# Half-batch pipelining of the last batch's normalisation and transposes at the attention-to-second-FFN boundary, with the last head's output products regrouped

A Trainium2 kernel in raw Bass, reviewed for correctness before it was run.

## The reference

~~~python
import numpy as np
import jax
import jax.numpy as jnp
def _softmax(x, axis=-1):
    return jax.nn.softmax(x, axis=axis)
def _gelu(x):
    return jax.nn.gelu(x, approximate=True)
def _silu(x):
    return jax.nn.silu(x)
def _sigmoid(x):
    return jax.nn.sigmoid(x)
def _layernorm(x, axis=-1, eps=1e-05):
    m = jnp.mean(x, axis=axis, keepdims=True)
    v = jnp.var(x, axis=axis, keepdims=True)
    return (x - m) / jnp.sqrt(v + eps)
def _scatter_add(tgt, idx, src, axis=0):
    return tgt.at[idx].add(src)
def _segment_sum(src, seg, n):
    return jax.ops.segment_sum(src, seg, n)
kernel_name = 'mk_macaron_d1_jaxref_r8_1e36f4'
def setup_inputs(seed: int=0):
    np.random.seed(seed)
    _w = jnp.asarray
    def _L0_attn_setup():
        import jax, jax.numpy as jnp
        import numpy as np
        from math import sqrt
        DIM, RANK, NHEADS = (128, 64, 16)
        B, T = (2, 256)
        key = jax.random.key(seed)
        kx, kq, kk, kv = jax.random.split(key, 4)
        QK_a = sqrt(6.0 / (RANK + DIM))
        VO_a = sqrt(6.0 / (NHEADS * DIM + DIM))
        x = jax.random.normal(kx, (B, T, DIM), dtype=jnp.float32)
        Q = jax.random.uniform(kq, (NHEADS, RANK, DIM), jnp.float32, -QK_a, QK_a)
        K = jax.random.uniform(kk, (NHEADS, RANK, DIM), jnp.float32, -QK_a, QK_a)
        VO = jax.random.uniform(kv, (NHEADS, DIM, DIM), jnp.float32, -VO_a, VO_a)
        return {'x': x, 'Q': Q, 'K': K, 'VO': VO}
    _L0_attn_in = _L0_attn_setup()
    def _L0_ffn_setup():
        import jax, jax.numpy as jnp
        import numpy as np
        GROUP = 16
        EPS = 1e-05
        def _dequant(q, scale):
            w = q.astype(jnp.float32) / 7.5 - 1.0
            return w * jnp.repeat(scale, GROUP, axis=1)
        def _qlora_linear(x, q, scale, bias, la, lb):
            w = _dequant(q, scale)
            base = jnp.einsum('btd,od->bto', x, w) + bias
            lora = jnp.einsum('btr,or->bto', jnp.einsum('btd,rd->btr', x, la), lb)
            return base + lora
        def _layernorm(x, g, b):
            mu = jnp.mean(x, axis=-1, keepdims=True)
            var = jnp.mean(jnp.square(x - mu), axis=-1, keepdims=True)
            return (x - mu) * jax.lax.rsqrt(var + EPS) * g + b
        key = jax.random.key(seed)
        ks = jax.random.split(key, 6)
        D, R, B, T = (128, 32, 8, 512)
        x = jax.random.normal(ks[0], (B, T, D), dtype=jnp.float32)
        qweights = jax.random.randint(ks[1], (6, D, D), 0, 16, dtype=jnp.int32)
        scales = jax.random.uniform(ks[2], (6, D, D // GROUP), dtype=jnp.float32)
        biases = jax.random.normal(ks[3], (6, D), dtype=jnp.float32) * 0.02
        lora_a = jax.random.normal(ks[4], (6, R, D), dtype=jnp.float32) * 0.02
        lora_b = jax.random.normal(ks[5], (6, D, R), dtype=jnp.float32) * 0.02
        ln_gamma = jnp.ones((3, D), dtype=jnp.float32)
        ln_beta = jnp.zeros((3, D), dtype=jnp.float32)
        return {'x': x, 'qweights': qweights, 'scales': scales, 'biases': biases, 'lora_a': lora_a, 'lora_b': lora_b, 'ln_gamma': ln_gamma, 'ln_beta': ln_beta}
    _L0_ffn_in = _L0_ffn_setup()
    _d = {'L0_attn_x': _L0_attn_in['x'], 'L0_attn_Q': _L0_attn_in['Q'], 'L0_attn_K': _L0_attn_in['K'], 'L0_attn_VO': _L0_attn_in['VO'], 'L0_ffn_qweights': _L0_ffn_in['qweights'], 'L0_ffn_scales': _L0_ffn_in['scales'], 'L0_ffn_biases': _L0_ffn_in['biases'], 'L0_ffn_lora_a': _L0_ffn_in['lora_a'], 'L0_ffn_lora_b': _L0_ffn_in['lora_b'], 'L0_ffn_ln_gamma': _L0_ffn_in['ln_gamma'], 'L0_ffn_ln_beta': _L0_ffn_in['ln_beta']}
    _x0 = _d['L0_attn_x']
    _d['L0_attn_x'] = jax.random.normal(jax.random.fold_in(jax.random.key(seed), 1), (8, 512, 128), dtype=_x0.dtype)
    del _x0
    return _d
def reference(L0_attn_x, L0_attn_Q, L0_attn_K, L0_attn_VO, L0_ffn_qweights, L0_ffn_scales, L0_ffn_biases, L0_ffn_lora_a, L0_ffn_lora_b, L0_ffn_ln_gamma, L0_ffn_ln_beta):
    def _L0_attn_ref(x, Q, K, VO):
        import jax, jax.numpy as jnp
        import numpy as np
        from math import sqrt
        DIM, RANK, NHEADS = (128, 64, 16)
        B, T = (2, 256)
        dim = x.shape[-1]
        xq = jnp.einsum('btd,hrd->bthr', x, Q)
        xk = jnp.einsum('bud,hrd->buhr', x, K)
        scores = jnp.einsum('bthr,buhr->bthu', xq, xk) / sqrt(dim)
        attn = jax.nn.softmax(scores, axis=3)
        return jnp.einsum('bthu,bud,hde->bte', attn, x, VO)
    def _L0_ffn_ref(x, qweights, scales, biases, lora_a, lora_b, ln_gamma, ln_beta):
        import jax, jax.numpy as jnp
        import numpy as np
        GROUP = 16
        EPS = 1e-05
        def _dequant(q, scale):
            w = q.astype(jnp.float32) / 7.5 - 1.0
            return w * jnp.repeat(scale, GROUP, axis=1)
        def _qlora_linear(x, q, scale, bias, la, lb):
            w = _dequant(q, scale)
            base = jnp.einsum('btd,od->bto', x, w) + bias
            lora = jnp.einsum('btr,or->bto', jnp.einsum('btd,rd->btr', x, la), lb)
            return base + lora
        def _layernorm(x, g, b):
            mu = jnp.mean(x, axis=-1, keepdims=True)
            var = jnp.mean(jnp.square(x - mu), axis=-1, keepdims=True)
            return (x - mu) * jax.lax.rsqrt(var + EPS) * g + b
        h = x
        for blk in range(3):
            i0, i1 = (2 * blk, 2 * blk + 1)
            y = _qlora_linear(h, qweights[i0], scales[i0], biases[i0], lora_a[i0], lora_b[i0])
            y = _layernorm(y, ln_gamma[blk], ln_beta[blk])
            y = jax.nn.gelu(y, approximate=False)
            y = _qlora_linear(y, qweights[i1], scales[i1], biases[i1], lora_a[i1], lora_b[i1])
            h = y + h
        return h
    x = L0_attn_x
    x = x + 0.5 * _L0_ffn_ref(_layernorm(x, axis=-1), L0_ffn_qweights, L0_ffn_scales, L0_ffn_biases, L0_ffn_lora_a, L0_ffn_lora_b, L0_ffn_ln_gamma, L0_ffn_ln_beta)
    x = x + _L0_attn_ref(_layernorm(x, axis=-1), L0_attn_Q, L0_attn_K, L0_attn_VO)
    x = x + 0.5 * _L0_ffn_ref(_layernorm(x, axis=-1), L0_ffn_qweights, L0_ffn_scales, L0_ffn_biases, L0_ffn_lora_a, L0_ffn_lora_b, L0_ffn_ln_gamma, L0_ffn_ln_beta)
    return x
_drawn_inputs = setup_inputs
def setup_inputs(seed=0):
    import zlib
    import numpy as np
    out = dict(_drawn_inputs(seed))
    spreads = {'L0_ffn_ln_gamma': (1.0, 0.2), 'L0_ffn_ln_beta': (0.0, 0.1)}
    factors = {'L0_ffn_biases': 4.573, 'L0_ffn_lora_a': 5.124, 'L0_ffn_lora_b': 5.261}
    for name, (base, spread) in spreads.items():
        noise = np.random.default_rng([zlib.crc32(name.encode()), seed]).standard_normal(out[name].shape)
        drawn = base * np.exp(spread * noise) if base else spread * noise
        out[name] = jnp.asarray(drawn.astype(out[name].dtype))
    for name, factor in factors.items():
        out[name] = (out[name] * factor).astype(out[name].dtype)
    return out
~~~

## The kernel before

This version passed the check below.

Parts that the change does not touch are left out, as marked.

~~~python
import concourse.bass as bass
from concourse import mybir
from contextlib import ExitStack
F32 = mybir.dt.float32
F16 = mybir.dt.float16
BF16 = mybir.dt.bfloat16
I32 = mybir.dt.int32
ALU = mybir.AluOpType
ACT = mybir.ActivationFunctionType
AX = mybir.AxisListType
def macaron(nc, x_d, q_d, k_d, vo_d, qw_d, sc_d, bias_d, la_d, lb_d, gam_d, bet_d, out_d):
    B, T, D = x_d.shape
    H = vo_d.shape[0]
    R = q_d.shape[1] // H
    NL = qw_d.shape[1]
    NB = NL // 2
    G = sc_d.shape[0]
    LR = la_d.shape[0]
    TT = T // 128
    NT = B * TT
    SG = B // 2
    NH = B * H
    RW = D + 1
    UNITS = B // 2
    STEPS = NB * UNITS
    NTOP = 3
    LN_EPS = 1e-5
    MAGIC = float(0x5F3759DF)
    EXPONENT = 0x7F800000
    ONE_BITS2 = float(254 << 23)
    QK_TOP = 2.0 ** -4
    VO_CLAMP = 2.0 ** 14
    ROOT, MIDDLE = 0.6123724579811096, 2.041241407394409
    ctx = ExitStack()
    with ctx:
        def sb(name, shape, dt=F32):
            return ctx.enter_context(nc.sbuf_tensor(name, shape, dt))
        def sem(name):
            return ctx.enter_context(nc.semaphore(name))
# ... lines 40 to 97 left out
        RING = 4
# ... lines 99 to 104 left out
        M_ROW = slice(R, R + 32)
# ... lines 106 to 112 left out
        ps = ctx.enter_context(nc.psum_tensor("ps", [128, 8, 512], F32))
        BANKS = [[5, 4, 0, 1, 2, 3, 6, 7], [0, 1, 2, 3, 5, 4, 6, 7]]
# ... lines 115 to 211 left out
        HPB = H
        SLOTS = range(2, NH)
        PARTS = 6
# ... lines 215 to 227 left out
        AHEAD = {"attn": {n: attn_slots(n) for n in range(1, B)}, "ffn": {m: ffn_slots(m) for m in range(B - 1)}}
        MEANS = sorted((AHEAD[kind][b]["means"][0], kind, b) for kind in AHEAD for b in AHEAD[kind])
        def nth_mean(kind, b):
            return [key[1:] for key in MEANS].index((kind, b)) + 1
        def late_at(k, kind, what):
            return [(b, part) for b, slots in AHEAD[kind].items() for part, at_slot in enumerate(slots[what])
                    if at_slot == k]
        def half_tiles(b, h):
            return slice(b * TT + 2 * h, b * TT + 2 * h + 2)
        def half_cols(h):
# ... lines 238 to 240 left out
        V_IN = [0, 4, 6]
        A_IN = [1, 2, 3, 5, 7]
        def wait_xhat0(eng, b):
            if b in V_IN:
                eng.wait_ge(xhat_v, V_IN.index(b) + 1)
            else:
                eng.wait_ge(xhat_a, A_IN.index(b) + 1)
        def wait_attn_xhat(eng, n, h):
            if n == 0 and h == 0:
                eng.wait_ge(xhat_v, len(V_IN) + 1)
            else:
                eng.wait_ge(xat_a, 2 * n + h)
# ... lines 253 to 331 left out
        def _(pool):
# ... lines 333 to 402 left out
            def clear_heads(part):
                pool.wait_ge(rstd_ready, part + 5)
                if part == 0:
                    pool.memset(head_ops[64:128, :, 3, :], 0.0).then_inc(prep_p, 1)
                else:
                    pool.memset(head_ops[64:65, 2 * part - 2:2 * part, 3, :], 1.0).then_inc(prep_p, 1)
                pool.wait_ge(prep_p, 6 + part)
            def middle_norm():
                summed, plain, tiles = slice(2 * TT, 3 * TT), slice(3 * TT, 4 * TT), slice(2 * TT, 4 * TT)
                v, y, r, u = var[:, tiles], rstd[:, tiles], rs_t[:, tiles], rs_u[:, tiles]
                pool.wait_ge(sums_done, 2)
# ... lines 414 to 425 left out
            pool.wait_ge(w_first_in, 16 * (G + 1))
            scale_weights(wt[:, 0:2, :], slice(0, 2)).then_inc(first_scaled, 1)
            middle_norm()
            pool.wait_ge(w_rest_in, 16 * (G + 1))
            scale_weights(w_rest[:, :, :], slice(2, NL)).then_inc(rest_scaled, 1)
            for i in range(STEPS):
                newton(0, i)
                if i == 1:
                    pool.wait_ge(a_in, 16 * 4)
                if i in (1, 2, 3):
                    for h in range(0 if i == 1 else 4 * i, 4 * i + 4, 2):
                        fold_last(h)
                if i in (4, 5, 6):
                    clear_heads(i - 4)
                if i in (9, 10):
                    weight_low(i - 9)
            pool.wait_ge(xhat_v, len(V_IN) + 1)
            vo_low(0)
            vo_low(1)
# ... lines 445 to 454 left out
            def p_low(k, a):
                pool.wait_ge(phi_done, 2 * k + (a + 1))
                rows = slice(2 * a, 2 * a + 2)
                pool.tensor_tensor(p_lo[:, k % 2, rows, :], p32[:, k % 2, rows, :], p_hi[:, k % 2, rows, :],
                                   ALU.subtract).then_inc(plo_done, 1)
# ... lines 460 to 462 left out
                pool.wait_ge(o_scaled, k + 1)
                b = k // HPB
                rows = x[:, b * TT:(b + 1) * TT, :]
                pool.tensor_tensor(rows, rows, o_sb[:, k % 2, :, :], ALU.add).then_inc(x_added, 1)
            def late(k):
                for kind in ("attn", "ffn"):
                    for b, part in late_at(k, kind, "newton"):
                        late_newton(kind, b, part)
                for n, h in late_at(k, "attn", "low"):
                    xn_low(n, h)
            def slot(k):
                if k >= 3:
                    add_out(k - 3)
                for a in range(2):
                    if k >= 2:
                        pool.wait_ge(av_half, 2 * (k - 2) + (a + 1))
                    p_low(k, a)
                late(k)
            for k in range(NH):
                slot(k)
            add_out(NH - 3)
            newton(1, 0)
            for i in range(1, STEPS):
                newton(1, i)
        @block.scalar
        def _(act):
            act.dma_start(bias[:, :], bias_d).then_inc(bias_in, 16)
            act.dma_start(la[:, :, :], la_d).then_inc(lora_in, 16)
            act.dma_start(lb[:, :, :], lb_d).then_inc(lora_in, 16)
            act.dma_start(qw[:, 0:2, :], qw_d[:, 0:2, :]).then_inc(w_first_in, 16)
            for g in range(G // 2):
                load_scales(act, g, slice(0, 2), w_first_in)
            act.wait_ge(consts, 2)
            nc.scalar.activation(gelu_warm[:, :], mean_mat[:, 0:1], ACT.Gelu)
            nc.scalar.activation(ident_b[:, :], ident[:, :], ACT.Copy).then_inc(prep_a, 1)
            def pre(b):
                act.wait_ge(pre_t, b + 1)
                nc.scalar.activation(hT[:, b, :], bank[0][b], ACT.Copy).then_inc(h0_ready, 1)
            def pre_half(b, h, src):
                act.wait_ge(pre_t, 3 * B if b == B - 1 else B + 2 * b + h + 1)
                dst = hT[:, b, half_cols(h)].rearrange("p (a t) -> p a t", a=2)
                nc.scalar.activation(dst, src, ACT.Copy).then_inc(h0_ready, 1)
            def apply_half(b, h, done):
                for t in range(b * TT + 2 * h, b * TT + 2 * h + 2):
                    ins = nc.scalar.activation(xhat[:, t, :], x[:, t, :], ACT.Identity, scale=rstd[:, t:t + 1],
                                               bias=shift[:, t:t + 1])
                ins.then_inc(done, 1)
            def norm_apply(b):
                for t in range(b * TT, (b + 1) * TT):
                    ins = nc.scalar.activation(xhat[:, t, :], x[:, t, :], ACT.Identity, scale=rstd[:, t:t + 1],
                                               bias=shift[:, t:t + 1])
                ins.then_inc(xhat_a, 1)
            def squares(f, i, halves=(0, 1)):
                for c, b in [unit_batches(i)[c] for c in halves]:
                    act.wait_ge(lin1_done, at(f, i, c))
                    for t in range(TT):
                        cols = slice(t * D, (t + 1) * D)
                        ins = nc.scalar.activation(work_b[:, b, cols], bank[f][b][:, cols], ACT.Square,
                                                   accum_out=sumsq[:, i % UNITS, c * TT + t:c * TT + t + 1])
                    ins.then_inc(sq_ready, 1)
            def gelu(f, i, halves=(0, 1)):
                n = i // UNITS
                for c, b in [unit_batches(i)[c] for c in halves]:
                    act.wait_ge(z_turned, at(f, i, c))
                    nc.scalar.activation(work_a[:, b, :], bank[f][b], ACT.Gelu, scale=gam[:, n:n + 1],
                                         bias=bet[:, n:n + 1]).then_inc(gl_ready, 1)
            def weight_halves(i):
                if i in (8, 9):
                    n = i - 8
                    act.wait_ge(w_scaled, n + 1)
                    nc.scalar.activation(w_hi[:, n, :], qk32[:, n, :], ACT.Copy).then_inc(prep_a, 1)
                if i in (10, 11):
                    h = i - 10
                    heads = slice(h * H // 2, (h + 1) * H // 2)
                    act.wait_ge(w_scaled, 3 + h)
                    nc.scalar.activation(vo_hi[:, heads, 0:D], vo32[:, heads, :], ACT.Copy).then_inc(prep_a, 1)
                if i == 11:
                    nc.scalar.activation(vo_hi[:, :, D:D + 1].rearrange("p h a -> p (h a)"),
                                         ident[:, D - 1:D].to_broadcast([128, H]), ACT.Identity,
                                         scale=inv2[:, 2:3]).then_inc(prep_a, 1)
            def halves_tokens(b, h):
                wait_attn_xhat(act, b, h)
                tiles = half_tiles(b, h)
                nc.scalar.activation(xn_hi[:, tiles, 0:D - 1], xhat[:, tiles, 0:D - 1], ACT.Copy).then_inc(xnh_ready, 1)
            def halves_turned(b, h, src):
                act.wait_ge(xn_t, 2 if b == 0 else 2 * b + h + 1)
                dst = xt_hi[:, b, half_cols(h)].rearrange("p (a t) -> p a t", a=2)
                nc.scalar.activation(dst, src, ACT.Copy).then_inc(xth_ready, 1)
            def input_sums(b):
                act.wait_ge(x_in[b], 16)
                for t in range(TT):
                    cols = slice(t * D, (t + 1) * D)
                    ins = nc.scalar.activation(work_b[:, b, cols], x[:, b * TT + t, :], ACT.Identity, scale=1.0 / D,
                                               accum_out=mv[:, b * TT + t, 0:1])
                ins.then_inc(sums_done, 1)
                act.wait_ge(sums_done, 1)
                for t in range(TT):
                    cols = slice(t * D, (t + 1) * D)
                    ins = nc.scalar.activation(work_b[:, b, cols], x[:, b * TT + t, :], ACT.Square, scale=-1.0,
                                               bias=mv[:, b * TT + t, 0:1], accum_out=mv[:, b * TT + t, 1:2])
                ins.then_inc(sums_done, 1)
# ... lines 564 to 573 left out
            act.wait_ge(moments_ready, 1)
            norm_apply(1)
            bias_rows_copied()
            pre(0)
# ... lines 578 to 580 left out
            act.wait_ge(middle_ready, 1)
            norm_apply(2)
            norm_apply(3)
            pre(2)
            act.wait_ge(moments_ready, 2)
            norm_apply(5)
            pre(3)
            pre(4)
            squares(0, 1)
            pre(5)
            norm_apply(7)
            act.wait_ge(gb_in, 32)
            gelu(0, 0)
# ... lines 594 to 724 left out
        def _(dve):
# ... lines 726 to 777 left out
            def norm_sigmas(tiles):
                rsqrt(tiles)
                nc.vector.scalar_tensor_tensor(shift[:, tiles], mv[:, tiles, 0], -1.0, rstd[:, tiles], ALU.mult,
                                               ALU.mult).then_inc(moments_ready, 1)
            def norm_apply(tiles):
                for t in range(tiles.start, tiles.stop):
                    ins = nc.vector.tensor_scalar(xhat[:, t, :], x[:, t, :], mv[:, t, 0:1], rstd[:, t:t + 1],
                                                  ALU.subtract, ALU.mult)
                ins.then_inc(xhat_v, 1)
            def batch_tiles(b, count=1):
                return slice(b * TT, (b + count) * TT)
            def late_means(b):
# ... lines 790 to 857 left out
            def split(b, h, src):
                dve.wait_ge(xth_ready, 2 if b == 0 else 2 * b + h + 1)
                lo, hi = [t[:, b, half_cols(h)].rearrange("p (a t) -> p a t", a=2) for t in (xt_lo, xt_hi)]
                nc.vector.tensor_tensor(lo, src, hi, ALU.subtract).then_inc(xsplit_done, 1)
# ... lines 862 to 930 left out
            def reduce_max(pair, t):
                dve.wait_ge(max_mm, 4 * pair + t + 1)
                nc.vector.tensor_reduce(mcol[:, pair % 2, :, t, 0], max_ps[pair == 1][t % 2], AX.X, ALU.max,
                                        negate=True).then_inc(max_red, 1)
            def row_max(k):
                pair, ring = k // 2, k % 4
# ... lines 937 to 944 left out
            def y_low(k):
                dve.wait_ge(yh_ready, k + 1)
                nc.vector.tensor_tensor(y_lo[:, :], y_ps, y_hi[:, :], ALU.subtract).then_inc(yl_ready, 1)
            def scale_out(k):
                if k >= 1:
# ... lines 950 to 957 left out
                nc.vector.tensor_tensor(o_sb[:, k % 2, :, :].rearrange("p (a b) d -> p a b d", a=2),
                                        o_ps[:, :, :, 0:D], scale, ALU.mult).then_inc(o_scaled, 1)
            def scale_add(k):
                dve.wait_ge(o_scaled, k)
                dve.wait_ge(o_done, k + 1)
                link(dve, nc.vector.reciprocal(rinv[:, :].rearrange("p (a b) -> p a b", a=2), o_ps[:, :, :, D]))
                dve.wait_ge(x_added, NH - 2)
                for t in range(TT):
                    row = x[:, (k // HPB) * TT + t, :]
                    ins = nc.vector.scalar_tensor_tensor(row, o_ps[:, t // 2, t % 2, 0:D], rinv[:, t:t + 1], row,
                                                         ALU.mult, ALU.add)
                ins.then_inc(o_scaled, 1)
            def late(k):
                for n, h in late_at(k, "attn", "stats"):
                    dve.wait_ge(x1_ready, n + 1)
                    norm_stats(half_tiles(n, h))
                for n, part in late_at(k, "attn", "means"):
                    late_means(n)
                for n, h in late_at(k, "attn", "turn"):
                    split(n, h, late_ps)
                for m, h in late_at(k, "ffn", "stats"):
                    dve.wait_ge(x_added, HPB * (m + 1))
                    norm_stats(half_tiles(m, h))
                for m, part in late_at(k, "ffn", "means"):
                    late_means(m)
# ... lines 983 to 985 left out
            def slot(k):
# ... lines 987 to 1001 left out
                if k + ahead < NH:
# ... lines 1003 to 1005 left out
                    if k % 2 == 0:
                        k_low(pair, buf)
                    else:
                        q_low(pair, buf)
            k_low(0, 0)
            q_low(0, 0)
            for t in range(TT):
                reduce_max(0, t)
            row_max(0)
            k_low(1, 1)
            reduce_max(1, 0)
            row_max(1)
            reduce_max(1, 1)
            q_low(1, 1)
            reduce_max(1, 2)
            pair_free(2, 0)
            k_low(2, 0)
            reduce_max(1, 3)
            row_max(2)
            q_low(2, 0)
            reduce_max(2, 0)
            y_low(0)
            reduce_max(2, 1)
            pair_free(3, 1)
            k_low(3, 1)
            row_max(3)
            reduce_max(2, 2)
            scale_out(0)
            reduce_max(2, 3)
            y_low(1)
            late(1)
            q_low(3, 1)
            for k in SLOTS:
                slot(k)
            z_scaled(1, 0)
            scale_add(NH - 1)
            dve.wait_ge(o_scaled, NH)
            norm_stats(batch_tiles(B - 1))
            norm_means(batch_tiles(B - 1))
            z_scaled(1, 1)
            norm_sigmas(batch_tiles(B - 1))
            dve.wait_ge(moments_ready, 4)
            norm_apply(batch_tiles(B - 1))
            seed(1, 2)
            def add_bias(i):
                for c, b in unit_batches(i):
                    dve.wait_ge(lin1_done, at(1, i, c))
                    nc.vector.tensor_scalar(hT[:, b, :], hT[:, b, :], bias[:, NL - 1:NL], None,
                                            ALU.add).then_inc(h_biased, 1)
            def step(i):
                for c in range(2):
                    if i < STEPS - UNITS:
                        step_h(1, i, c)
                    else:
                        step_x(1, i, c)
            for i in range(3, STEPS - 1):
                step(i - 3)
                seed(1, i)
                z_scaled(1, i - 1)
                if i >= STEPS - UNITS:
                    add_bias(i)
            z_scaled(1, STEPS - 2)
            seed(1, STEPS - 1)
            add_bias(STEPS - 1)
            step(STEPS - 4)
            z_scaled(1, STEPS - 1)
            for i in range(STEPS - 3, STEPS - 1):
                step(i)
            step_x(1, STEPS - 1, 0)
            for h in range(2):
                rows = half_tiles(B - 1, h)
                dve.wait_ge(end_half, h + 1)
                nc.vector.scalar_tensor_tensor(x[:, rows, :], half_of(bank[1][2 + h], 0), 0.5, x[:, rows, :], ALU.mult,
                                               ALU.add).then_inc(x_half, 1)
        @block.tensor
        def _(pe):
            def keep_warm(count):
                for n in range(count):
                    nc.tensor.matmul(warm_ps, mean_mat[:, :], mean_mat[:, :], start=True, stop=True)
            pe.wait_ge(consts, 1)
            keep_warm(9)
            pe.wait_ge(bias_in, 16)
            nc.tensor.matmul(bmean_ps, mean_mat[:, :], bias[:, :], start=True, stop=True).then_inc(bmean_done, 1)
            keep_warm(2)
            pe.wait_ge(consts, 2)
            pe.wait_ge(bias_split, 1)
            pe.wait_ge(prep_a, 1)
            for n in range(NB + 1):
                ins = nc.tensor.matmul(brow_ps[:, n * D:(n + 1) * D], bias_parts[:, n, :], ident_b[:, :],
                                       start=True, stop=True)
            ins.then_inc(bias_turned, 1)
            pe.wait_ge(lora_in, 32)
            for n in range(2):
                ins = nc.tensor.matmul(lora_first[:, n * D:(n + 1) * D], la[:, n, :], lb[:, n, :], start=True, stop=True)
            ins.then_inc(prep_pe, 1)
            for n in range(2, NL):
                ins = nc.tensor.matmul(lora_rest[:, (n - 2) * D:(n - 1) * D], la[:, n, :], lb[:, n, :],
                                       start=True, stop=True)
            ins.then_inc(prep_pe, 1)
            keep_warm(13)
# ... lines 1106 to 1113 left out
            def x_tile(b):
                return lambda t: xhat[:, b * TT + t, :]
            def pre(b):
                wait_xhat0(pe, b)
                turn(bank[0][b], x_tile(b), pre_t)
            def lin1(f, i, halves=(0, 1)):
                n = i // UNITS
                for c, b in [unit_batches(i)[c] for c in halves]:
                    if n == 0:
                        pe.wait_ge(h0_ready, B + 2 * b + 2 if f else b + 1)
                    else:
                        pe.wait_ge(h_ready, (f * (NB - 1) + n - 1) * B + b + 1)
                    row = bias_rows[:, n, :].rearrange("p (a d) -> p a d", a=1).to_broadcast([128, TT, D])
                    nc.tensor.matmul(bank[f][b].rearrange("p (t d) -> p t d", d=D), ones_b[:, :], row,
                                     start=True, stop=False)
                    for t in range(TT):
                        ins = nc.tensor.matmul(bank[f][b][:, t * D:(t + 1) * D], hT[:, b, t * 128:(t + 1) * 128],
                                               wt[:, 2 * n, :], start=False, stop=(t == TT - 1))
                    ins.then_inc(lin1_done, 1)
            def turn_z(f, i, halves=(0, 1)):
                for c, b in [unit_batches(i)[c] for c in halves]:
                    pe.wait_ge(z_full, at(f, i, c))
                    for t in range(TT):
                        cols = slice(t * 128, (t + 1) * 128)
                        ins = nc.tensor.transpose(bank[f][b][:, cols], work_b[:, b, cols], ident[:, :])
                    ins.then_inc(z_turned, 1)
            def turn_tops(i):
# ... lines 1141 to 1143 left out
            def spread_tops(i):
                pe.wait_ge(top_ready, 1)
                pe.wait_ge(z_full, at(0, i, 0))
                nc.tensor.matmul(top_cols, mean_mat[0:NTOP, :], top_diag[:, 0:NTOP], start=True,
                                 stop=True).then_inc(top_spread, 1)
            def lin2(f, i, halves=(0, 1)):
                n = i // UNITS
                for c, b in [unit_batches(i)[c] for c in halves]:
                    pe.wait_ge(gl_ready, at(f, i, c))
                    if n < NB - 1:
                        nc.tensor.matmul(bank[f][b], wt[:, 2 * n + 1, :], work_a[:, b, :], start=True,
                                         stop=True).then_inc(lin2_done, 1)
                        continue
                    if f == 1:
                        pe.wait_ge(h_biased, b + 1)
                    for t in range(TT):
                        cols = slice(t * 128, (t + 1) * 128)
                        nc.tensor.matmul(bank[f][b][:, cols], hT[:, b, cols], ident[:, :], is_transpose=True,
                                         start=(t == 0), stop=False)
                    if f == 0:
                        row = bias_rows[:, NB, :].rearrange("p (a d) -> p a d", a=1).to_broadcast([128, TT, D])
                        nc.tensor.matmul(bank[f][b].rearrange("p (t d) -> p t d", d=D), ones_b[:, :], row,
                                         start=False, stop=False)
                    for t in range(TT):
                        cols = slice(t * 128, (t + 1) * 128)
                        ins = nc.tensor.matmul(bank[f][b][:, cols], work_a[:, b, cols], wt[:, 2 * n + 1, :],
                                               start=False, stop=(t == TT - 1))
                    ins.then_inc(lin2_done, 1)
            pre(0)
# ... lines 1173 to 1189 left out
            pre(7)
            lin2(0, 0)
            lin1(0, 3)
            turn_z(0, 1)
            for i in range(4, STEPS):
# ... lines 1195 to 1197 left out
                if i == STEPS - 1:
                    lin2(0, STEPS - 4, [0])
                    turn_z(0, STEPS - 3)
                    lin2(0, STEPS - 4, [1])
                    break
                lin2(0, i - 3, [0])
                if i == 6:
                    turn_tops(i - 2)
                if i == 7:
                    spread_tops(i - 2)
                lin2(0, i - 3, [1])
                if i == 6:
                    pe.wait_ge(top_ready, 1)
                if i == 7:
                    pe.wait_ge(pow_ready, 1)
                turn_z(0, i - 2)
            lin2(0, STEPS - 3, [0])
            turn_z(0, STEPS - 2)
            lin2(0, STEPS - 3, [1])
            lin2(0, STEPS - 2, [0])
            for h in range(2):
                wait_attn_xhat(pe, 0, h)
                turn_half(half_of(bank[0][0], h), x_tile(0), h, xn_t)
            lin2(0, STEPS - 2, [1])
            def project(dst, which, col, batch, done):
                hi = w_hi[:, which, bass.ds(col, 128)]
                lo = w_lo[:, which, bass.ds(col, 128)]
                xh = xt_hi[:, bass.ds(batch, 1), :].rearrange("p a t -> p (a t)")
                xl = xt_lo[:, bass.ds(batch, 1), :].rearrange("p a t -> p (a t)")
                nc.tensor.matmul(dst, hi, xh, start=True, stop=False)
                nc.tensor.matmul(dst, hi, xl, start=False, stop=False)
                nc.tensor.matmul(dst, lo, xh, start=False, stop=True).then_inc(done, 1)
            def maxima(pair, t):
                buf = pair % 2
                for e in range(2):
                    half = slice(64 * e, 64 * e + 64)
                    ins = nc.tensor.matmul(max_ps[pair == 1][t % 2][:, e, :], pair_ops[half, buf, 0, t * 128:(t + 1) * 128],
                                           pair_ops[half, buf, 2, :], start=True, stop=True)
                ins.then_inc(max_mm, 1)
            def scores(k, ring, a):
                for u in (2 * a, 2 * a + 1):
                    keys = slice(u * 128, (u + 1) * 128)
                    nc.tensor.matmul(s_ps[a][:, u % 2, :], k1[:, ring, keys], q1[:, ring, :], start=True, stop=False)
                    ins = nc.tensor.matmul(s_ps[a][:, u % 2, :], k2[:, ring, keys], q2[:, ring, :],
                                           start=False, stop=True)
                ins.then_inc(s_done, 1)
            def weigh(k, u):
                row = (k // HPB) * TT + u
                nc.tensor.matmul(y_ps, xn_hi[:, row, :], p_hi[:, k % 2, u, :], start=(u == 0), stop=False)
                nc.tensor.matmul(y_ps, xn_lo[:, row, :], p_hi[:, k % 2, u, :], start=False, stop=False)
                ins = nc.tensor.matmul(y_ps, xn_hi[:, row, :], p_lo[:, k % 2, u, :], start=False, stop=(u == TT - 1))
                if u % 2 == 1:
                    ins.then_inc(av_half, 1)
            def outputs(k):
                vh, vl = vo_hi[:, k % HPB, 0:RW], vo_lo[:, k % HPB, :]
                pe.wait_ge(yh_ready, k + 1)
                if k >= 1:
                    pe.wait_ge(o_scaled, k)
                pe.wait_ge(*late_reader[0])
                for t in range(TT):
                    cols = slice(t * 128, (t + 1) * 128)
                    o = o_ps[:, t // 2, t % 2, :]
                    nc.tensor.matmul(o, y_hi[:, cols], vh, start=True, stop=False)
                    nc.tensor.matmul(o[:, 0:D], y_hi[:, cols], vl, start=False, stop=False)
                    if t == 0:
                        pe.wait_ge(yl_ready, k + 1)
                    ins = nc.tensor.matmul(o, y_lo[:, cols], vh, start=False, stop=True)
                ins.then_inc(o_done, 1)
            def project_k(pair):
                batch = 2 * pair // HPB
                if 2 * pair % HPB == 0:
                    pe.wait_ge(xsplit_done, 2 * batch + 2)
                if pair in (1, 2):
                    pe.wait_ge(kl_ready, pair)
                elif pair:
                    pe.wait_ge(ql_ready, pair)
                project(pj_ps, 1, (2 * pair % HPB) * R, batch, k_proj)
            def project_q(pair):
                if pair == 1:
                    pe.wait_ge(ql_ready, 1)
                elif pair:
                    pe.wait_ge(kl_ready, pair + 1)
                project(q_ps[pair], 0, (2 * pair % HPB) * R, 2 * pair // HPB, q_proj)
            late_reader = [(x1_ready, B)]
            def late_turn(k, src, h, done, sem_read, count):
                pe.wait_ge(*late_reader[0])
                if k >= 1:
                    pe.wait_ge(o_scaled, k)
                turn_half(late_ps, src, h, done)
                late_reader[0] = (sem_read, count)
            def late(k):
                for n, h in late_at(k, "attn", "turn"):
                    wait_attn_xhat(pe, n, h)
                    late_turn(k, x_tile(n), h, xn_t, xsplit_done, 2 * n + h + 1)
                for m, h in late_at(k, "ffn", "turn"):
                    pe.wait_ge(xff_a, 2 * m + h + 1)
                    late_turn(k, x_tile(m), h, pre_t, h0_ready, B + 2 * m + h + 1)
            def head_ready(k):
                ring = k % 4
                pe.wait_ge(m_ready, k + 1)
                pe.wait_ge(spread_done[ring // 2][ring % 2], 80 * (k // 4 + 1))
            def pair_ready(pair):
                pe.wait_ge(qh_ready, pair + 1)
                pe.wait_ge(kh_ready, pair + 1)
            def slot(k):
                if k < NH - 1:
                    head_ready(k + 1)
                    for a in range(2):
                        if k + 3 < NH:
                            pe.wait_ge(max_red, 2 * k + (7 + a))
                        else:
                            pe.wait_ge(exp_done, 2 * k + (1 + a))
                        scores(k + 1, (k + 1) % 4, a)
# ... lines 1311 to 1331 left out
                if k + 6 - k % 2 < NH:
                    if k % 2 == 0:
                        project_k((k + 6) // 2)
                    else:
                        project_q((k + 5) // 2)
                late(k)
# ... lines 1338 to 1349 left out
            maxima(0, 1)
            lin2(0, STEPS - 1, [0])
            pe.wait_ge(max_red, 1)
            maxima(0, 2)
# ... lines 1354 to 1356 left out
            project_q(1)
            lin2(0, STEPS - 1, [1])
            pair_ready(1)
            pe.wait_ge(half_out, 2)
# ... lines 1361 to 1384 left out
            pair_ready(2)
            pe.wait_ge(exp_done, 3)
            maxima(2, 0)
            weigh(0, 3)
            pe.wait_ge(exp_done, 4)
            maxima(2, 1)
            project_k(3)
            head_ready(2)
            pe.wait_ge(max_red, 9)
            scores(2, 2, 0)
            pe.wait_ge(yl_ready, 1)
            pe.wait_ge(plo_done, 3)
            weigh(1, 0)
            pe.wait_ge(prep_p, 12)
            pe.wait_ge(prep_a, 6)
            outputs(0)
            pe.wait_ge(max_red, 10)
            scores(2, 2, 1)
            pe.wait_ge(exp_done, 5)
            maxima(2, 2)
            weigh(1, 1)
            pe.wait_ge(plo_done, 4)
            weigh(1, 2)
            pe.wait_ge(exp_done, 6)
            maxima(2, 3)
            weigh(1, 3)
            project_q(3)
            for k in SLOTS:
                if k == NH - 1:
                    pe.wait_ge(exp_done, 2 * NH)
                slot(k)
            lin1(1, 2, [0])
            outputs(NH - 1)
            pe.wait_ge(yl_ready, NH)
            turn_z(1, 0, [0])
            lin1(1, 2, [1])
            turn_z(1, 0, [1])
            lin2(1, 0)
            turn_z(1, 1)
            lin2(1, 1, [0])
            pe.wait_ge(o_scaled, NH)
            pe.wait_ge(*late_reader[0])
            lin1(1, 3, [0])
            pe.wait_ge(xhat_v, len(V_IN) + 2)
            for h in range(2):
                turn_half(half_of(bank[1][B - 1], h), x_tile(B - 1), h, pre_t)
            lin2(1, 1, [1])
            lin1(1, 3, [1])
            for i in range(4, STEPS - 1):
                lin1(1, i)
                if i > 4:
                    lin2(1, i - 3)
                turn_z(1, i - 2)
            lin1(1, STEPS - 1)
            turn_z(1, STEPS - 3)
            lin2(1, STEPS - 4)
            turn_z(1, STEPS - 2)
            lin2(1, STEPS - 3)
            lin2(1, STEPS - 2, [0])
            turn_z(1, STEPS - 1)
            lin2(1, STEPS - 2, [1])
            lin2(1, STEPS - 1, [0])
            pe.wait_ge(gl_ready, at(1, STEPS - 1, 1))
            pe.wait_ge(h_biased, B)
            pe.wait_ge(x1_ready, B + 4)
            for h in range(2):
                for t in range(2):
                    cols = slice((2 * h + t) * 128, (2 * h + t + 1) * 128)
                    dst = bank[1][2 + h][:, t * 128:(t + 1) * 128]
                    nc.tensor.matmul(dst, hT[:, B - 1, cols], ident[:, :], is_transpose=True, start=True, stop=False)
                    ins = nc.tensor.matmul(dst, work_a[:, B - 1, cols], wt[:, NL - 1, :], start=False, stop=True)
                ins.then_inc(end_half, 1)
def kernel(**inputs):
    import numpy as np
    import concourse.bacc as bacc
    from concourse.bass_utils import run_bass_kernel_spmd
    a = {n: np.asarray(v) for n, v in inputs.items()}
    D = a["L0_attn_x"].shape[2]
    arrays = {
        "x": a["L0_attn_x"],
        "wq": a["L0_attn_Q"].transpose(2, 0, 1).reshape(D, -1),
        "wk": a["L0_attn_K"].transpose(2, 0, 1).reshape(D, -1),
        "wvo": a["L0_attn_VO"],
        "qweights": a["L0_ffn_qweights"].transpose(2, 0, 1),
        "scales": a["L0_ffn_scales"].transpose(2, 0, 1),
# ... lines 1470 to 1475 left out
    arrays = {n: np.ascontiguousarray(v) for n, v in arrays.items()}
    nc = bacc.Bacc("TRN2", target_bir_lowering=False, num_devices=1)
    args = [nc.dram_tensor(n + "_dram", v.shape, mybir.dt.from_np(v.dtype), kind="ExternalInput").ap()
            for n, v in arrays.items()]
    out = nc.dram_tensor("out", a["L0_attn_x"].shape, F32, kind="ExternalOutput").ap()
    macaron(nc, *args, out)
    r = run_bass_kernel_spmd(nc, [{n + "_dram": v for n, v in arrays.items()}], core_ids=[0])
    return r.results[0]["out"]
~~~

## The change

The change shortens the serial tail between the last attention head and the second FFN pass over batch 7. The Vector engine now publishes the normalised batch in two halves, so the PE can transpose the first half while the second is still being computed, and the Scalar engine can copy each half as soon as it is turned. For the last head, the high-part products of two output tiles in different PSUM banks are issued before the wait on `yl_ready`. `lin2(1, 1, [0])` moves behind `lin1(1, 3, [0])` so that it fills the time spent waiting for the normalised half.

~~~diff
--- before.py
+++ after.py
@@ -498,9 +498,9 @@
             def pre(b):
                 act.wait_ge(pre_t, b + 1)
                 nc.scalar.activation(hT[:, b, :], bank[0][b], ACT.Copy).then_inc(h0_ready, 1)
             def pre_half(b, h, src):
-                act.wait_ge(pre_t, 3 * B if b == B - 1 else B + 2 * b + h + 1)
+                act.wait_ge(pre_t, B + 2 * b + h + 1)
                 dst = hT[:, b, half_cols(h)].rearrange("p (a t) -> p a t", a=2)
                 nc.scalar.activation(dst, src, ACT.Copy).then_inc(h0_ready, 1)
             def apply_half(b, h, done):
                 for t in range(b * TT + 2 * h, b * TT + 2 * h + 2):
@@ -1044,9 +1044,10 @@
             norm_means(batch_tiles(B - 1))
             z_scaled(1, 1)
             norm_sigmas(batch_tiles(B - 1))
             dve.wait_ge(moments_ready, 4)
-            norm_apply(batch_tiles(B - 1))
+            for h in range(2):
+                norm_apply(half_tiles(B - 1, h))
             seed(1, 2)
             def add_bias(i):
                 for c, b in unit_batches(i):
                     dve.wait_ge(lin1_done, at(1, i, c))
@@ -1253,16 +1254,23 @@
                 pe.wait_ge(yh_ready, k + 1)
                 if k >= 1:
                     pe.wait_ge(o_scaled, k)
                 pe.wait_ge(*late_reader[0])
-                for t in range(TT):
-                    cols = slice(t * 128, (t + 1) * 128)
-                    o = o_ps[:, t // 2, t % 2, :]
+                def high(t):
+                    cols, o = slice(t * 128, (t + 1) * 128), o_ps[:, t // 2, t % 2, :]
                     nc.tensor.matmul(o, y_hi[:, cols], vh, start=True, stop=False)
                     nc.tensor.matmul(o[:, 0:D], y_hi[:, cols], vl, start=False, stop=False)
-                    if t == 0:
+                def low(t):
+                    cols, o = slice(t * 128, (t + 1) * 128), o_ps[:, t // 2, t % 2, :]
+                    return nc.tensor.matmul(o, y_lo[:, cols], vh, start=False, stop=True)
+                groups = [(0, 2), (1,), (3,)] if k == NH - 1 else [(t,) for t in range(TT)]
+                for n, group in enumerate(groups):
+                    for t in group:
+                        high(t)
+                    if n == 0:
                         pe.wait_ge(yl_ready, k + 1)
-                    ins = nc.tensor.matmul(o, y_lo[:, cols], vh, start=False, stop=True)
+                    for t in group:
+                        ins = low(t)
                 ins.then_inc(o_done, 1)
             def project_k(pair):
                 batch = 2 * pair // HPB
                 if 2 * pair % HPB == 0:
@@ -1420,14 +1428,14 @@
             lin1(1, 2, [1])
             turn_z(1, 0, [1])
             lin2(1, 0)
             turn_z(1, 1)
-            lin2(1, 1, [0])
             pe.wait_ge(o_scaled, NH)
             pe.wait_ge(*late_reader[0])
             lin1(1, 3, [0])
-            pe.wait_ge(xhat_v, len(V_IN) + 2)
+            lin2(1, 1, [0])
             for h in range(2):
+                pe.wait_ge(xhat_v, len(V_IN) + 2 + h)
                 turn_half(half_of(bank[1][B - 1], h), x_tile(B - 1), h, pre_t)
             lin2(1, 1, [1])
             lin1(1, 3, [1])
             for i in range(4, STEPS - 1):
~~~

## The check

The check is the build for the chip, then a run in the instruction-level simulator with its race detector on. The run must end, and the outputs must be finite and agree with the reference within bounds. The ways it can end:

A. it passes
B. a data race: two accesses to the same memory (SBUF, PSUM or DRAM) that nothing orders, a PSUM bank conflict among them
C. a semaphore race: a wait that different increments can meet, or an increment or clear that is not ordered with a wait and can change what the wait sees
D. deadlock or hang: instructions wait on each other for ever, whether the build finds the cycle, the simulator stops, or the run times out
E. NaN or inf turns up in an output or on the way
F. wrong values: finite, but they differ from the reference by more than the check allows
G. a read of memory that was never written or still holds another tile's data, or an access out of bounds
H. the build refuses the kernel: no space, an operand or instruction that the hardware rules do not allow, or a check of the builder such as low-precision accumulation
I. the chip stops the program with an error

## The review, before the run

Constants: B = 8, TT = 4, H = 16, NH = 128, UNITS = 4, `len(V_IN)` = 3.

**Batch 7's transposes and copies (highest risk).** The PE runs `turn_half(half_of(bank[1][B - 1], h), x_tile(B - 1), h, pre_t)` for h = 0 and 1. `BANKS[1][7]` is 7, so both halves land in PSUM bank 7, in different columns, over all 128 partitions.

The Scalar engine reads them in `pre_half`. The old wait for b = 7 was `3 * B` = 24 for both halves, so no read began until both transposes were complete. The new wait is B + 14 + h + 1, which is 23 for h = 0 and 24 for h = 1.

At `pre_t` = 23 the Scalar engine may read columns 0–255 of bank 7. The PE's only condition before writing columns 256–511 is `pe.wait_ge(xhat_v, len(V_IN) + 2 + h)` = 6, which the Vector engine raises. No visible wait on `h0_ready` = 23 stands between the two halves, so nothing shown orders the PE's second write against the Scalar read.

The times also overlap. The Vector engine finishes half 1 only two `tensor_scalar` ops after half 0, so the PE continues almost at once while the 256-column copy starts. The bytes are disjoint, but the Trainium skill's PSUM page counts a PE write beside a ScalarE read in one bank and quadrant as a collision, even at disjoint columns.

The surrounding code respects this rule:
- `late_turn` waits for the previous reader before it writes `late_ps`.
- `halves_turned` waits `2 if b == 0`, because batch 0's halves share `bank[0][0]`.
- `split` waits `2 if b == 0`, which the data alone would not require for h = 0.
- The closing `end_half` code puts its halves in separate banks, `bank[1][2 + h]`.

The removed `3 * B` was the same guard. The left-out Scalar lines could order the two only by waiting for the second transpose before the first copy, and the new threshold exists to avoid that.

**Counts.**
- `pre_t`: 8 from `pre`, 14 from late halves of batches 0–6, then 23 and 24. Both waits are reachable.
- `xhat_v`: 3 early, the 4th for attention, then 5 and 6. The PE waits for 5 and 6; the other visible waits are for at most 4.
- `h0_ready`: `lin1(1, 3, [1])` waits 8 + 14 + 2 = 24, which both copies supply.

**Normalised tiles in SBUF.** PE reads tiles 28–29 after count 5 while the Vector engine writes 30–31. They are disjoint, and half 1 is covered by count 6.

**`outputs(NH - 1)`.** `o_ps[:, t // 2, t % 2, :]` puts t = 0, 1 in one bank and t = 2, 3 in the other: four tiles of 129 fp32 exceed 2 KiB, two fit. The group (0, 2) therefore opens one accumulation in each bank. `high(1)` and `high(3)` set `start=True` only after `low(0)` and `low(2)` have closed theirs, so no open group loses its written bits.

The waits on `o_scaled` and `late_reader` still precede the first write. `yl_ready` is awaited before the first `low`. `o_done` still rises once, on the last `low(3)`. Other heads keep the old order.

**Move of `lin2(1, 1, [0])`.** `turn_z(1, 1)` needs `z_scaled(1, 1)`, which follows `dve.wait_ge(o_scaled, NH)` on the Vector engine. `o_scaled` is therefore already 128 when the PE reaches its wait. `late_reader` asks for 22, supplied by the attention slots. `lin1(1, 3, [0])` writes bank 6, freed by `scale_add`; `lin2(1, 1, [0])` writes bank 2. The order of `lin1_done` and of `lin2_done` increments is unchanged. No cycle appears.

**Numerics, shapes, initialisation.** The same products are summed in the same order within each tile, no new operand forms appear, and `hT` halves are disjoint.

**Least trusted place:** `act.wait_ge(pre_t, B + 2 * b + h + 1)` for b = 7, where the Scalar read of bank 7 can run beside the PE write to it.

Chances: A 14%, B 79%, C 1%, D 2%, E 0.5%, F 1.5%, G 0.5%, H 0.5%, I 1%.

Forecast: B

## The result

The version failed with a data race.

~~~text
PsumBankConflict: PSUM bank conflict (core 0): PE WRITE(ps) and the earlier Activation READ(ps) both use PSUM bank 7, partitions 0-31, and nothing orders them: the earlier instruction is Activation instruction #1078 and engine PE is only synchronized with Activation instructions through #1076. Two engines may not access one 2048-byte PSUM bank within the same 32-partition quadrant at the same time, reads included and whether or not their bytes overlap (here partitions 0-127 on Activation and 0-127 on PE): the bank is one single-ported RAM per partition and the hardware does not arbitrate. On trn2 the NEFF runs to completion and NRT reports TRAINIUM_NC_ERROR_TYPE_PSUM_COLLISION (NRT_EXEC_COMPLETED_WITH_ERR, code 1004), a colliding read can return corrupted data and a colliding Activation or DVE write is mostly dropped; measured for every pairing of a PE write, an Activation read or write and a DVE read or write in one block, clean across quadrants and across banks. Order the two with a semaphore wait, or put them on different banks. (neuron-cc's scheduler fences such pairs, in a pass concourse does not run; Tile serializes the accesses to each PSUM bank.)
Prior Instruction I-5402 : ACT Activation wait:S[pre_t]>=23 out=[dt.float32@hT_set+3584:[[4096, 128], [1, 256]]] in=[dt.float32@ps_set+3584:[[4096, 128], [1, 256]], 0, 1, 0] func=ActivationFunctionType.Copy  update:S[h0_ready]++1
Current Instruction I-16835 :  PE Matmult wait:S[xhat_v]>=6 out=[dt.float32@ps_set+3840:[[4096, 128], [1, 128]]] in=[dt.float32@ident_set:[[128, 128], [1, 128]], dt.float32@work_a_set+3840:[[4096, 128], [1, 128]]] start_tensor_calc=True stop_tensor_calc=True is_transpose=True tile_size=(128, 128) tile_position=(0, 0) 
~~~

## The repair

A later version passed the same check. Against the failing version:

~~~diff
--- before.py
+++ after.py
@@ -493,19 +493,19 @@
             for g in range(G // 2):
                 load_scales(act, g, slice(0, 2), w_first_in)
             act.wait_ge(consts, 2)
             nc.scalar.activation(gelu_warm[:, :], mean_mat[:, 0:1], ACT.Gelu)
             nc.scalar.activation(ident_b[:, :], ident[:, :], ACT.Copy).then_inc(prep_a, 1)
             def pre(b):
                 act.wait_ge(pre_t, b + 1)
                 nc.scalar.activation(hT[:, b, :], bank[0][b], ACT.Copy).then_inc(h0_ready, 1)
             def pre_half(b, h, src):
-                act.wait_ge(pre_t, B + 2 * b + h + 1)
+                act.wait_ge(pre_t, 3 * B if b == B - 1 else B + 2 * b + h + 1)
                 dst = hT[:, b, half_cols(h)].rearrange("p (a t) -> p a t", a=2)
                 nc.scalar.activation(dst, src, ACT.Copy).then_inc(h0_ready, 1)
             def apply_half(b, h, done):
                 for t in range(b * TT + 2 * h, b * TT + 2 * h + 2):
                     ins = nc.scalar.activation(xhat[:, t, :], x[:, t, :], ACT.Identity, scale=rstd[:, t:t + 1],
                                                bias=shift[:, t:t + 1])
                 ins.then_inc(done, 1)
             def norm_apply(b):
                 for t in range(b * TT, (b + 1) * TT):
~~~

## Why

**The fault.** Batch 7 is turned in two halves, both into one PSUM bank. `BANKS[1]` ends in 7, so `half_of(bank[1][B - 1], h)` is in bank 7 for h = 0 and h = 1, over all 128 partitions. The change lets the Scalar engine read one half while the PE writes the other.

Two edits bear on this. The first alone takes away the order; the second sets the wait that the PE is left with:

- In `pre_half` the wait became `act.wait_ge(pre_t, B + 2 * b + h + 1)`. For b = 7 that is 8 + 14 + 0 + 1 = 23 for h = 0 and 24 for h = 1. Before, both halves waited for `3 * B` = 24.
- The PE loop now waits for each half with `pe.wait_ge(xhat_v, len(V_IN) + 2 + h)`, which is 5 and then 6. The Vector engine raises that semaphore without having waited for this copy, so it says nothing about the Scalar engine's read of the first half.

**Order of events.**

1. The PE passes `xhat_v` at 5, turns the first half into columns 0–255 and brings `pre_t` to 23.
2. The Scalar copy for h = 0 may start.
3. The PE needs only `xhat_v` at 6 to write columns 256–511 of the same bank.
4. No wait of the PE between the two halves covers the copy.

**The message matches.**

- The prior instruction waits for `S[pre_t]>=23` and reads `ps_set+3584` for 256 elements. 3584 is 7 × 512, the start of bank 7. Its output `hT_set+3584` is batch 7, first half.
- The current instruction waits for `S[xhat_v]>=6`, which is 3 + 2 + 1, so h = 1. It writes `ps_set+3840`, which is 7 × 512 + 256, the first tile of the second half.
- The input offset 3840 is 30 × 128, tile 30 (7 × 4 + 2). The tool names it `work_a_set`. This fits `xhat` being a view of that memory, but the lines that would show it are left out.
- The PE was ordered only behind Activation instruction #1076, and the copy is #1078.

The bytes do not overlap. The shared bank and quadrants make the conflict.

**The repair.** It restores one line: `act.wait_ge(pre_t, 3 * B if b == B - 1 else B + 2 * b + h + 1)`. Both copies of batch 7 now wait for 24, the count reached when both halves have been turned. The second write therefore comes before the first read.

The next PE write to this bank, in `lin1(1, 3, [1])`, is held by its wait for `h0_ready` at 8 + 14 + 2 = 24, which both copies must supply. This is a cure: it adds the missing order. It gives up the early copy of the first half.

The whole difference from the failing version is that line. The split `norm_apply`, the two `xhat_v` waits, the regrouped `outputs` and the moved `lin2(1, 1, [0])` all stay, and the version passes. None of them breaks the check once both copies wait for 24.

**Not settled.** Two other cures fit the evidence and were not run: a PE wait for `h0_ready` at 23 between the halves, or the second half in another bank, if one is free at that point, which the printed lines do not show. The first keeps the early copy but delays the second transposes behind it. No run shows the timing cost of any of them.

## On a chip

Yes, it could do harm whenever the copy and the second transposes overlap in time: the Trainium skill's PSUM page says the hardware does not arbitrate, the run ends with status 1004, and a colliding read mostly returns wrong data, even at disjoint columns. Here that would be wrong values in `hT` for batch 7. No chip run is shown, so how often the two would meet is not known.

## The review in hindsight

The review was right in letter, place and mechanism. The deciding step was to work out the new threshold for b = 7 as 23 and then ask what else the PE waits for: "nothing shown orders the PE's second write against the Scalar read". It mapped both halves to bank 7 through `BANKS[1][7]` and did not let the disjoint columns close the question. The guards elsewhere in the code, such as `2 if b == 0` in `halves_turned`, suggested that the removed `3 * B` was the same kind of guard.

One small point was stated more firmly than the printed code allows. That `lin1(1, 3, [0])` writes a bank "freed by `scale_add`" depends on where `o_ps` lies, which is in lines left out. The repaired version keeps that order and passes, so nothing speaks against it.

## What to carry to other kernels

When one transfer through PSUM is split into halves for overlap, check whether both halves share a bank and quadrant. If they do, the reader of the first half must be ordered against the writer of the second, although their bytes are disjoint. A wait threshold that looks too strict for the data may be the only order that protects the bank, so before lowering it find another wait that orders the two engines, or move one half to another bank, after checking which accesses that bank has at that time.
